# A change to a kernel

A Trainium2 kernel in raw Bass. Each change is traced through the code before it is run; then its result is given, and at the end why.

## The inputs

From the reference program:

~~~python
kernel_name = 'mk_dlrm_tower_d1_rec_r8_a50d77'
~~~

The reference program's inputs, by name, type and shape:

~~~text
dense_ctx: float32 [2048, 16]
ids: int32 [2048, 32]
tbl_0: float32 [125000, 64]
tbl_1: float32 [12500, 64]
tbl_2: float32 [1250, 64]
tbl_3: float32 [12500, 64]
tbl_4: float32 [1000, 64]
tbl_5: float32 [125000, 64]
tbl_6: float32 [12500, 64]
tbl_7: float32 [1000, 64]
tbl_8: float32 [1000, 64]
tbl_9: float32 [1250, 64]
tbl_10: float32 [1250, 64]
tbl_11: float32 [125000, 64]
tbl_12: float32 [1250, 64]
tbl_13: float32 [12500, 64]
tbl_14: float32 [1000, 64]
tbl_15: float32 [1250, 64]
tbl_16: float32 [1000, 64]
tbl_17: float32 [12500, 64]
tbl_18: float32 [1250, 64]
tbl_19: float32 [12500, 64]
tbl_20: float32 [1000, 64]
tbl_21: float32 [12500, 64]
tbl_22: float32 [12500, 64]
tbl_23: float32 [1250, 64]
tbl_24: float32 [1000, 64]
tbl_25: float32 [1250, 64]
tbl_26: float32 [1000, 64]
tbl_27: float32 [1250, 64]
tbl_28: float32 [1000, 64]
tbl_29: float32 [1000, 64]
tbl_30: float32 [1000, 64]
tbl_31: float32 [1000, 64]
W_top1: float32 [512, 512]
b_top1: float32 [512]
W_top2: float32 [512, 256]
b_top2: float32 [256]
W_top3: float32 [256, 1]
L0_rec_W: float32 [496, 64, 64]
~~~

## The kernel

This version passes the check below. Parts that the changes do not touch are left out, as marked.

~~~python
from contextlib import ExitStack
import numpy as np
import concourse.bass as bass
from concourse import mybir
F32 = mybir.dt.float32
U32 = mybir.dt.uint32
ALU = mybir.AluOpType
ACT = mybir.ActivationFunctionType
AXIS = mybir.AxisListType
P = 128
BATCH = 2048
F = 32
D = 64
PAIRS = F // 2
BANK = 512
H1, H2 = 512, 256
WIDE = [128, 384, 512, 512, 512]
BLOCKS = len(WIDE)
FROM = [sum(WIDE[:t]) for t in range(BLOCKS)]
SUBS = [n // P for n in WIDE]
KEPT = 4
KEPT_COLS = KEPT * P
# ... lines 23 to 39 stand in the diff
for n in range(1, PAIRS):
    CHUNK_COL.append(col)
# ... lines 42 to 83 stand in the diff
        pool += 2.5 * SUBS[t]
        landed.append(pool + 2.5)
    def turn(where):
        nonlocal pe, act
        g = len(turned)
        turns.setdefault(where, []).append(g)
        pe = max(pe, landed[g]) + 0.25 + 0.46 * WIDE[g // PAIRS] / BANK
        act = max(act, pe) + 0.2 + WIDE[g // PAIRS] / 1200
        turned.append(pe)
        if g + 1 < BLOCKS * PAIRS:
            land(g + 1)
    def sum_up(where, most):
        nonlocal act
        while to_sum and (len(to_sum) > most or max(act, to_sum[0][2]) < pe):
            t, k, done = to_sum.pop(0)
            act = max(act, done + 0.1) + 0.245 * ACT_SEGS[t]
            acc_done.append(act)
            sums.setdefault(where, []).append((t, k))
    land(0)
# ... lines 103 to 113 stand in the diff
            pe += max(3.412 * WIDE[t - 1] / PARTS[t - 1] / BANK, 1.5) + 0.4
            act = max(act, pe) + 0.2 + WIDE[t - 1] / PARTS[t - 1] / 1200
        def may_turn():
            g = len(turned)
            if g >= BLOCKS * PAIRS:
                return False
# ... lines 120 to 161 stand in the diff
                sum_up((t, i), CSLOTS - 1)
                k = len(acc_done)
                if waiting == CSLOTS:
                    dve += waiting * reduce
                    waiting = 0
                if k:
                    dve = max(dve, acc_done[-1] if len(to_sum) == CSLOTS - 1 else 0)
# ... lines 169 to 178 stand in the diff
            dve += waiting * reduce
            waiting = 0
            if may_turn():
                turn((t, i, 2))
            if b == 0:
                sum_up((t, i), 0)
            pe += 1.706 * WIDE[t if b else max(t - 1, 0)] / BANK + 0.38
            if not crossed:
# ... lines 187 to 210 stand in the diff
                ident_in, sel_in, out):
    ctx = ExitStack()
    with ctx:
        def sb(name, cols, dt=F32):
            return ctx.enter_context(nc.sbuf_tensor(name, [P, cols], dt))
        def ps(name, cols):
            return ctx.enter_context(nc.psum_tensor(name, [P, cols], F32))
        def sem(name):
            return ctx.enter_context(nc.semaphore(name))
        w = sb("w", CHUNK_COL[-1])
        x = sb("x", PAIRS * BANK)
        kept = [sb(f"kept{v}", BANK // P * KEPT_COLS) for v in range(2)]
        raw = sb("raw", RAWS * BANK)
# ... lines 224 to 230 stand in the diff
        w3 = sb("w3", H2 // P)
        b1 = sb("b1", H1 // P)
        b2 = sb("b2", H2 // P)
        h1 = sb("h1", (H1 // P) * BANK)
        ident = sb("ident", P)
        sel = sb("sel", 62)
        idx = sb("idx", BATCH // P * F, U32)
        left = ps("left", RING * 2 * BANK)
        z_sum = ps("z_sum", BANK)
# ... lines 240 to 246 stand in the diff
        gathered = [sem(f"gathered{s}") for s in range(RAWS)]
        slot_free = sem("slot_free")
        x_turned = sem("x_turned")
        x_ready = sem("x_ready")
        mixed_in = sem("mixed_in")
        left_ready = sem("left_ready")
        prods_ready = sem("prods_ready")
        prods_summed = sem("prods_summed")
# ... lines 255 to 260 stand in the diff
        mlp_out = sem("mlp_out")
        mlp_taken = sem("mlp_taken")
        y_out = sem("y_out")
        low, high = slice(0, D), slice(D, P)
        def x_pair(t, k, rows=slice(0, P)):
            return x[rows, k * BANK:k * BANK + WIDE[t]]
        def left_bank(u, a, wide, rows=slice(0, P)):
            c = (u % RING * 2 + a) * BANK
            return left[rows, c:c + wide]
        def left_both(u, wide):
            c = u % RING * 2 * BANK
            return left[:, c:c + 2 * BANK].rearrange("p (a n) -> p a n", a=2)[:, :, 0:wide]
        def prods_both(q, wide):
            c = q % PSLOTS * 2 * BANK
            return prods[:, c:c + 2 * wide].rearrange("p (a n) -> p a n", a=2)
        def cprods_segs(k, first, last):
            c = k % CSLOTS * 2 * BANK
            return cprods[:, c + first * D:c + last * D]
        def cz_cols(t, k):
# ... lines 280 to 285 stand in the diff
        def raw_pair(r):
            return r // (PAIRS - KEPT) * PAIRS + KEPT + r % (PAIRS - KEPT)
        def rows_in(g):
# ... lines 289 to 294 stand in the diff
            v = t % 2 * BANK if c < 2 else 0
            return z[c][rows, v:v + WIDE[t]]
        def h2(t, j):
# ... lines 298 to 308 left out
        @block.sync
        def _(sp):
            early = SUBS[0] * F
# ... lines 312 to 318 stand in the diff
            def dense(t):
                if t >= 1:
                    sp.wait_ge(mlp_out, FIRST_LAYER[t - 1])
                sp.dma_start(z_chunk(t, 2, slice(DENSE_ROW, P)),
                             dense_t[:, FROM[t]:FROM[t] + WIDE[t]]).then_inc(dense_in, 16)
            def result(t):
                sp.wait_ge(mlp_taken, TOPS[t + 1])
                for s in range(SUBS[t]):
                    c = FROM[t] + s * P
                    sp.dma_start(out[:, c:c + P], h1[32 * s:32 * s + 1, 0:P]).then_inc(y_out, 16)
            sp.dma_start(idx[:, 0:early], ids[:, 0:early]).then_inc(idx_in[0], 16)
            for n in range(1, PAIRS):
                c = slice(CHUNK_COL[n - 1], CHUNK_COL[n])
                if n >= 4:
                    sp.wait_ge(x_turned, n - 3)
# ... lines 334 to 341 stand in the diff
                         w_top2.rearrange("(c p) n -> p c n", p=P)).then_inc(top_in, 16)
            sp.dma_start(w3[:, :], w_top3).then_inc(top_in, 16)
            sp.dma_start(b1[:, :], b_top1).then_inc(top_in, 16)
            sp.dma_start(b2[:, :], b_top2).then_inc(top_in, 16)
# ... lines 346 to 353 left out
            sp.wait_ge(y_out, 16 * (BATCH // P))
        @block.gpsimd
        def _(pool):
            for t in range(BLOCKS):
# ... lines 358 to 373 stand in the diff
                                c = r % RAWS * BANK + s * P + h * D
                                rows, landed = raw[:, c:c + D], gathered[r % RAWS]
                            pool.indirect_dma_start(
# ... lines 377 to 382 stand in the diff
            def side_free():
                nonlocal sides
                if sides:
                    what, count = SIDE[sides - 1]
                    if what == X:
# ... lines 388 to 405 stand in the diff
                        c = raw_number(g) % RAWS * BANK + s * P
# ... lines 407 to 417 stand in the diff
                if m is None:
                    pe.wait_ge(x_ready, t * PAIRS + 4 * n + 4)
                    nc.tensor.matmul(left_bank(u, 0, wide, low), w[low, c:c + D],
                                     x_pair(t, 4 * n, low), start=True, stop=True)
                    nc.tensor.matmul(left_bank(u, 0, wide, high), w[high, c + D:c + P],
                                     x_pair(t, 4 * n + 1, high), start=True, stop=True)
                    nc.tensor.matmul(left_bank(u, 1, wide, high), w[low, c + D:c + P],
                                     x_pair(t, 4 * n + 2, low), start=True, stop=True)
                    nc.tensor.matmul(left_bank(u, 1, wide, low), w[high, c:c + D],
                                     x_pair(t, 4 * n + 3, high), start=True, stop=True).then_inc(left_ready, 1)
                    return
                nc.tensor.matmul(left_bank(u, 0, wide), w[low, c:c + P], x_pair(t, m, low), start=True, stop=True)
                nc.tensor.matmul(left_bank(u, 1, wide), w[high, c:c + P], x_pair(t, m, high),
                                 start=True, stop=True).then_inc(left_ready, 1)
            def cross(t, k):
                (n, s), u = far_of(t, k), FAR_DONE[t][k] - 1
                c = CROSS_COL[n]
                if s == 0:
                    if t == 0:
                        pe.wait_ge(w_in[n - 1], 16)
                    pe.wait_ge(x_ready, t * PAIRS + n + 1)
                if u >= RING:
                    pe.wait_ge(prods_ready, u - RING + 1)
                cols = slice(n * BANK + s * P, n * BANK + (s + 1) * P)
# ... lines 442 to 451 stand in the diff
                    for v in range(SUBS[t]):
                        cols = slice(v * P, (v + 1) * P)
# ... lines 454 to 463 stand in the diff
                pe.wait_ge(act_summed, CSTART[t + 1])
                pe.wait_ge(dve_summed, CSTART[t + 1])
                for v in range(SUBS[t]):
# ... lines 467 to 478 stand in the diff
                        pe.wait_ge(dense_in, (t + 1) * 16)
                return nc.tensor.matmul(bank, w1[:, c * H1 + j * P:c * H1 + (j + 1) * P], part(t, h, z_chunk(t, c)),
                                        start=(c == Z_ORDER[0]), stop=(c == Z_ORDER[-1]))
# ... lines 482 to 485 left out
            def layer3(t):
                for c in range(H2 // P):
                    for s in range(SUBS[t]):
                        last = nc.tensor.matmul(side[32 * s:32 * s + 1, 0:P], w3[:, c:c + 1],
# ... lines 490 to 492 left out
            def top(t, o, h):
# ... lines 494 to 497 left out
                if o == MLPS - 1:
                    pe.wait_ge(mlp_taken, TOPS[t + 1] - 1)
                    last = layer3(t)
                else:
                    for k, c in enumerate(Z_ORDER):
                        last = layer1(t, o, c, bank, h) if o < H1 // P else layer2(t, o - H1 // P, k, bank, h)
                last.then_inc(mlp_out, 1)
            def finish(t):
                for j in range(H1 // P):
                    if j % 2 == 0:
                        pe.wait_ge(prods_ready, START[-1] - 2 + j // 2)
# ... lines 509 to 515 stand in the diff
                        last = layer1(t, j, c, tail_bank(j))
                        if c == Z_ORDER[-1]:
                            last.then_inc(mlp_out, 1)
                for j in range(H2 // P):
                    for c in range(H1 // P):
                        pe.wait_ge(mlp_taken, TOPS[t] + c + 1)
                        last = layer2(t, j, c, tail_bank(4 + j))
                    last.then_inc(mlp_out, 1)
                pe.wait_ge(mlp_taken, TOPS[t + 1] - 1)
                layer3(t).then_inc(mlp_out, 1)
            def serve(place):
                for o, h in PIECE_AT.get(place, []):
# ... lines 528 to 545 stand in the diff
                    for r in range(2 * b - 2, 2 * b):
# ... lines 547 to 553 stand in the diff
        def _(act):
            def take_x(g):
                t, n = divmod(g, PAIRS)
                act.wait_ge(x_turned, g + 1)
                if t >= 1:
                    act.wait_ge(prods_ready, USED[t - 1][n])
                nc.scalar.copy(x_pair(t, n), side[:, 0:WIDE[t]]).then_inc(x_ready, 1)
            def sum_cross(t, k):
                n, s = far_of(t, k)
# ... lines 563 to 569 stand in the diff
                for e in range(ACT_SEGS[t]):
                    c = cz_cols(t, k)[e]
                    one = cprods_segs(CSTART[t] + k, e, e + 1)
# ... lines 573 to 579 stand in the diff
                    act.wait_ge(mlp_out, FIRST_LAYER[t - 1])
                rows = slice(0, P if c < 2 else DENSE_ROW)
                nc.scalar.copy(z_chunk(t, c, rows), z_sum[rows, 0:WIDE[t]]).then_inc(z_ready, 1)
            def take_fourth(t):
                act.wait_ge(fourth_turned, t + 1)
# ... lines 585 to 590 stand in the diff
                    if o == 0 and h == 0 and t >= 1:
                        act.wait_ge(y_out, FROM[t] // P * 16)
                    nc.scalar.activation(part(t, h, h1[:, o * BANK:o * BANK + WIDE[t]]), bank, ACT.Relu,
# ... lines 594 to 598 left out
                else:
                    nc.scalar.copy(y(t), bank).then_inc(mlp_taken, 1)
            def serve(place):
                for o, h in PIECE_AT.get(place, []):
# ... lines 603 to 609 stand in the diff
                    sum_cross(t, k)
            act.dma_start(ident[:, :], ident_in).then_inc(consts_in, 16)
            act.dma_start(sel[:, :], sel_in).then_inc(consts_in, 16)
            for t in range(BLOCKS):
# ... lines 614 to 629 stand in the diff
            take_fourth(t)
            take_z(t, SUMMED - 1)
            for j in range(H1 // P):
                take_mlp(t, j, 0, tail_bank(j))
            for j in range(H2 // P):
                take_mlp(t, H1 // P + j, 0, tail_bank(4 + j))
            take_mlp(t, MLPS - 1, 0, made(t, MLPS - 1))
# ... lines 637 to 644 stand in the diff
                if m is None:
# ... lines 646 to 652 stand in the diff
            def cross(t, k):
                (n, s), u, q = far_of(t, k), FAR_DONE[t][k] - 1, CSTART[t] + k
                if q >= CSLOTS:
                    dve.wait_ge(act_summed, q - CSLOTS + 1)
                    dve.wait_ge(dve_summed, q - CSLOTS + 1)
                dve.wait_ge(left_ready, u + 1)
                by = kept[t % 2][:, s * KEPT_COLS:(s + 1) * KEPT_COLS]
                nc.vector.tensor_tensor(cprods_segs(q, 0, SEGS).rearrange("p (a n) -> p a n", a=2),
# ... lines 661 to 672 stand in the diff
                cols, e = cz_cols(t, k), ACT_SEGS[t]
                while e < SEGS:
                    more = next(m for m in range(SEGS - e, 0, -1) if cols[e + m - 1] - cols[e] == m - 1)
                    last = nc.vector.tensor_reduce(
                        cz[:, cols[e]:cols[e] + more],
                        cprods_segs(CSTART[t] + k, e, e + more).rearrange("p (a n) -> p a n", n=D),
                        AXIS.X, ALU.add)
                    e += more
                last.then_inc(dve_summed, 1)
# ... lines 682 to 696 stand in the diff
                sum_cross(*later.pop(0))
# ... lines 698 to 704 stand in the diff
    from concourse.bass_utils import run_bass_kernel_spmd
    w = inputs["L0_rec_W"]
    w_in = inputs["W_top1"]
    w_pairs = np.zeros((P, CHUNK_COL[-1]), w.dtype)
# ... lines 709 to 761 left out
~~~

## The check

Each version is built for the chip and then run in the instruction-level simulator with its race detector on. The run must end, and the outputs must be finite and agree with the reference within bounds. A version can fail by a data race, a semaphore race, a deadlock, NaN or inf, wrong values, a read of memory that it has not written, or a refusal by the build. The simulator fills memory that was never written with NaN and refuses most reads of bytes that still belong to an earlier tile.

## Change 1, to the kernel above

~~~diff
--- before.py
+++ after.py
@@ -23,17 +23,33 @@
 SEGS = 2 * 2 * KEPT
 ACT_SEGS = [12, 12, 12, 12, 12]
 CROSSES = [(PAIRS - KEPT) * s for s in SUBS]
-NEAR, GROUP = [], []
+LAST = BLOCKS - 1
+HELD = PAIRS - KEPT
+MIRRORS = [(m, s) for m in range(KEPT, HELD) for s in range(SUBS[LAST])]
+NEAR, GROUP, late = [], [], []
 for n in range(1, PAIRS):
-    more = [(m, n) for m in (range(n) if n < KEPT else range(KEPT, n))]
-    if n == PAIRS - 1 or n % 4 == 1 and n > 1:
-        more.append((None, 3 if n == PAIRS - 1 else n // 4 - 1))
+    more = [(m, n) for m in (range(n) if n < KEPT else range(KEPT, min(n, HELD)))]
+    if n == HELD - 1:
+        more, late = more[:3], more[3:]
+    if n > HELD:
+        late += [(m, n) for m in range(HELD, n)]
+    if n == HELD + 1:
+        late.append((None, 2))
+    if n % 4 == 1 and 1 < n < HELD:
+        more.append((None, n // 4 - 1))
     NEAR += more
     GROUP += [n] * len(more)
-NEARS = len(NEAR)
-OWN_AT = [NEAR.index((None, g)) for g in range(4)]
-STEPS = [NEARS + c for c in CROSSES]
+LATE = len(NEAR)
+NEAR += late + [(None, 3)]
+GROUP += [PAIRS - 1] * (len(NEAR) - LATE)
+MIRRORED = LATE - 32
+assert all(NEAR[MIRRORED + 8 * k + m - KEPT] == (m, HELD + k) for k in range(4) for m in range(KEPT, HELD))
+NEAR_OF = [[p for p in range(len(NEAR)) if t < LAST or not MIRRORED <= p < LATE] for t in range(BLOCKS)]
+NEARS = [len(steps) for steps in NEAR_OF]
+OWN_AT = [[steps.index(NEAR.index((None, g))) for g in range(4)] for steps in NEAR_OF]
+STEPS = [NEARS[t] + CROSSES[t] + (len(MIRRORS) if t == LAST else 0) for t in range(BLOCKS)]
 START = [sum(STEPS[:t]) for t in range(BLOCKS + 1)]
+NSTART = [sum(NEARS[:t]) for t in range(BLOCKS + 1)]
 CSTART = [sum(CROSSES[:t]) for t in range(BLOCKS + 1)]
 CROSS_COL, NEAR_COL, CHUNK_COL = {}, [], []
 col = 0
@@ -42,42 +58,54 @@
     if n >= KEPT:
         CROSS_COL[n] = col
         col += KEPT_COLS
-    for p in range(NEARS):
+    for p in range(LATE):
         if GROUP[p] == n:
             NEAR_COL.append(col)
             col += P
 CHUNK_COL.append(col)
+for p in range(LATE, len(NEAR)):
+    NEAR_COL.append(col)
+    col += P
+CHUNK_COL.append(col)
+HELD_STEP = CHUNK_COL[HELD] - CHUNK_COL[HELD - 1]
+assert all(NEAR_COL[p + 8] - NEAR_COL[p] == HELD_STEP for p in range(MIRRORED, LATE - 8))
 RING = 3
 PSLOTS = 8
 CSLOTS = 3
 RAWS = 4
-ROUNDS = NEARS // 2
+MSLOTS = RAWS * BANK // (2 * BANK)
+MIRROR_FROM = 34
 BURST = 4
-BURSTS = NEARS // BURST
-CHUNK_ROUNDS = [16, 16, 6]
-SUMMED = len(CHUNK_ROUNDS)
+ROUNDS = [n // 2 for n in NEARS]
+RSTART = [sum(ROUNDS[:t]) for t in range(BLOCKS + 1)]
+BURSTS = [n // BURST for n in NEARS]
+SUMMED = 3
 CHUNKS = SUMMED + 1
-CHUNK_END = [sum(CHUNK_ROUNDS[:c + 1]) for c in range(SUMMED)]
+def row_of(p):
+    return p // 2 // 16, p // 2 % 16
+CHUNK_END = [[sum(row_of(steps[2 * r])[0] <= c for r in range(ROUNDS[t])) for c in range(SUMMED)]
+             for t, steps in enumerate(NEAR_OF)]
+SUMMED_DONE = [[t * SUMMED + c + 1 - (t == LAST and c > 0) for c in range(SUMMED)] for t in range(BLOCKS)]
 DENSE = 16
 DENSE_ROW = P - DENSE
-CROSS_ROWS = [r for r in range(DENSE_ROW) if r % 32 >= 2 * CHUNK_ROUNDS[-1]]
+CROSS_ROWS = [r for r in range(DENSE_ROW) if r % 32 >= 2 * (row_of(len(NEAR) - 1)[1] + 1)]
 Z_ORDER = [0, 1, 3, 2]
 MLPS = H1 // P + H2 // P + 1
 PARTS = [2 if WIDE[t] == BANK and t < BLOCKS - 1 else 1 for t in range(BLOCKS)]
 PIECES = [[(o, h) for o in range(MLPS) for h in range(1 if o == MLPS - 1 else PARTS[t])] for t in range(BLOCKS)]
 TOPS = [sum(len(PIECES[v]) for v in range(t)) for t in range(BLOCKS + 1)]
 FIRST_LAYER = [TOPS[t] + H1 // P * PARTS[t] for t in range(BLOCKS)]
-def chunk_of(r):
-    c = next(c for c in range(SUMMED) if r < CHUNK_END[c])
-    return c, r - (CHUNK_END[c] - CHUNK_ROUNDS[c])
 def schedule():
     order, turns, pieces, cross, sums, waiting = [], {}, {}, {}, {}, 0
     pool, pe, dve, act = 4.0, 0.0, 0.0, 0.0
-    turned, landed, left_done, acc_done, to_sum = [], [], [], [], []
+    turned, landed, left_done, acc_done, to_sum, folded = [], [], [], [], [], []
+    crossed_at = [0] * BLOCKS
     def land(g):
         nonlocal pool
         t, n = divmod(g, PAIRS)
-        if n >= KEPT:
+        if t == LAST and n == HELD:
+            pool = max(pool, crossed_at[t - 1])
+        elif n >= KEPT and (t < LAST or n < HELD):
             r = t * (PAIRS - KEPT) + n - KEPT - RAWS
             if r >= 0:
                 pool = max(pool, turned[r // (PAIRS - KEPT) * PAIRS + KEPT + r % (PAIRS - KEPT)])
@@ -103,11 +131,15 @@
     for t in range(BLOCKS):
         here = []
         order.append(here)
-        near, far, todo = 0, 0, list(PIECES[t - 1]) if t else []
+        near, far, mirror, todo = 0, 0, 0, list(PIECES[t - 1]) if t else []
         crossed = t == 0
-        spread = (BURSTS - 1) / len(todo) if len(todo) > H1 // P + MLPS else 0
+        spread = (BURSTS[t] - 1) / len(todo) if len(todo) > H1 // P + MLPS else 0
         last, since = {}, -9
         reduce = (64 * (SEGS - ACT_SEGS[t]) + 150) / 960
+        last_near = {}
+        for j, p in enumerate(NEAR_OF[t]):
+            for n in range(4 * NEAR[p][1], 4 * NEAR[p][1] + 4) if NEAR[p][0] is None else NEAR[p]:
+                last_near[n] = j
         def make(where):
             nonlocal pe, act
             pieces.setdefault(where, []).append(todo.pop(0))
@@ -120,42 +152,62 @@
             if g // PAIRS == t:
                 return pe > landed[g] + 1
             n = g % PAIRS
-            free = near > OWN_AT[0] if n < KEPT else near == NEARS or near > NEAR.index((n, PAIRS - 1)) \
-                if n < PAIRS - 1 else False
+            free = near > last_near[n]
             return g // PAIRS == t + 1 and free and (n < KEPT or far >= (n - KEPT + 1) * SUBS[t]) \
                 and len(here) > last.get(n, 0) + 3 and pe > landed[g] + 1
         for i in range(STEPS[t]):
             ready = len(turned) - t * PAIRS
-            can_near = near < NEARS and ready > GROUP[near]
+            p = NEAR_OF[t][near] if near < NEARS[t] else None
+            can_near = p is not None and ready > GROUP[p]
             can_far = far < CROSSES[t] and ready > KEPT + far // SUBS[t]
-            due = far * (NEARS - 7) < (near - 7) * CROSSES[t]
-            while not (can_near or can_far) or not can_near and near < NEARS \
+            if t < LAST:
+                due, can_mirror = far * (NEARS[t] - 7) < (near - 7) * CROSSES[t], False
+            else:
+                due = far * MIRROR_FROM < i * 19 if i < MIRROR_FROM else \
+                    (far - 19) * (STEPS[t] - MIRROR_FROM - 8) < (i - MIRROR_FROM) * (CROSSES[t] - 19)
+                can_mirror = mirror < len(MIRRORS) and len(turned) > t * PAIRS + HELD and \
+                    len(landed) == BLOCKS * PAIRS and pe > landed[-1] + 1 and \
+                    mirror * (STEPS[t] - 8 - MIRROR_FROM) < (i - MIRROR_FROM) * len(MIRRORS)
+            while not (can_near or can_far or can_mirror) or not can_near and near < NEARS[t] \
                     and (near < 7 or pe > landed[len(turned)] + 1):
                 while todo and crossed and pe + 1.5 < landed[len(turned)]:
                     make((t, i, 0))
                 turn((t, i, 0))
                 ready += 1
-                can_near = near < NEARS and ready > GROUP[near]
+                can_near = near < NEARS[t] and ready > GROUP[NEAR_OF[t][near]]
                 can_far = far < CROSSES[t] and ready > KEPT + far // SUBS[t]
             since += 1
             sum_up((t, i), CSLOTS)
-            if since == 5 and crossed and todo and near // BURST > spread * (len(PIECES[t - 1]) - len(todo)):
+            done = len(PIECES[t - 1]) - len(todo)
+            if t < LAST and since == 5 and crossed and todo and near // BURST > spread * done:
                 make((t, i, 1))
+            if t == LAST and since == 2 and may_turn():
+                turn((t, i, 1))
+            elif t == LAST and since > 2 and crossed and todo and                     (i - MIRROR_FROM // 2) * len(PIECES[t - 1]) > done * (STEPS[t] - MIRROR_FROM // 2 - 6):
+                make((t, i, 1))
+                since = 0
             u = len(left_done)
             if u >= RING:
                 pe = max(pe, left_done[u - RING])
-            if can_near and not (can_far and due):
+            if can_near and not (can_far and due) and not can_mirror:
                 here.append(near)
-                if NEAR[near][0] is None:
-                    for n in range(4 * NEAR[near][1], 4 * NEAR[near][1] + 4):
-                        last[n] = i
-                else:
-                    last[NEAR[near][0]] = last[NEAR[near][1]] = i
+                m, n = NEAR[p]
+                for k in range(4 * n, 4 * n + 4) if m is None else (m, n):
+                    last[k] = i
                 near += 1
                 pe += 0.853 * WIDE[t] / BANK
                 dve = max(dve, pe + 0.2) + (2 * WIDE[t] + 150) / 960
+            elif can_mirror and not (can_far and due):
+                here.append(NEARS[t] + CROSSES[t] + mirror)
+                pe += 0.853
+                if mirror >= MSLOTS:
+                    dve = max(dve, folded[mirror - MSLOTS])
+                dve = max(dve, pe + 0.2) + 1.22
+                folded.append(max(dve, folded[-1] if folded else 0) + 3.3)
+                left_done.append(dve)
+                mirror += 1
             else:
-                here.append(NEARS + far)
+                here.append(NEARS[t] + far)
                 last[KEPT + far // SUBS[t]] = i
                 far += 1
                 pe += 0.853
@@ -169,10 +221,13 @@
                 dve = max(dve, pe + 0.2) + 1.22
                 to_sum.append((t, far - 1, dve))
                 left_done.append(dve)
+                crossed_at[t] = dve
                 waiting += 1
-            if here[-1] < NEARS:
+            if here[-1] < NEARS[t]:
                 left_done.append(dve)
-            if here[-1] >= NEARS or near % BURST:
+            if t == LAST and i == STEPS[t] - 3:
+                cross[t, i, 3] = True
+            if here[-1] >= NEARS[t] or near % BURST:
                 continue
             b = near // BURST - 1
             since = 0
@@ -187,24 +242,30 @@
                 cross[t, i, 3] = True
                 crossed = True
                 pe += 0.7
-        assert not todo, (t, todo)
+        assert not todo
     sum_up((BLOCKS, 0), 0)
     return order, turns, pieces, cross, sums
 ORDER, TURN_AT, PIECE_AT, CROSS_AT, SUM_AT = schedule()
-NEAR_DONE = [[START[t] + ORDER[t].index(p) + 1 for p in range(NEARS)] for t in range(BLOCKS)]
-FAR_DONE = [[START[t] + ORDER[t].index(NEARS + k) + 1 for k in range(CROSSES[t])] for t in range(BLOCKS)]
-USED = [[max([NEAR_DONE[t][p] for p in range(NEARS)
-              if NEAR[p][0] is None and NEAR[p][1] == n // 4 or NEAR[p][0] is not None and n in NEAR[p]]
+NEAR_DONE = [[START[t] + ORDER[t].index(j) + 1 for j in range(NEARS[t])] for t in range(BLOCKS)]
+FAR_DONE = [[START[t] + ORDER[t].index(NEARS[t] + k) + 1 for k in range(CROSSES[t])] for t in range(BLOCKS)]
+MIRROR_DONE = [START[LAST] + ORDER[LAST].index(NEARS[LAST] + CROSSES[LAST] + k) + 1 for k in range(len(MIRRORS))]
+USED = [[max([NEAR_DONE[t][j] for j, (m, k) in enumerate(NEAR[p] for p in NEAR_OF[t])
+              if m is None and k == n // 4 or m is not None and n in (m, k)]
              + [FAR_DONE[t][k] for k in range(CROSSES[t]) if KEPT + k // SUBS[t] == n])
-         for n in range(PAIRS)] for t in range(BLOCKS)]
+         for n in range(PAIRS)] for t in range(LAST)]
 PLACES = [(t, i, w) for t in range(BLOCKS) for i in range(STEPS[t]) for w in range(4)]
-X, MLP, FOURTH = range(3)
+X, MLP, FOURTH, SECOND = range(4)
 SIDE = []
+SECOND_AT = (LAST, STEPS[LAST] - 3, 3)
 for place in PLACES:
     SIDE += [(MLP, TOPS[place[0] - 1] + PIECES[place[0] - 1].index(piece) + 1) for piece in PIECE_AT.get(place, [])]
     SIDE += [(X, g + 1) for g in TURN_AT.get(place, [])]
-    SIDE += [(FOURTH, place[0])] if place in CROSS_AT else []
+    if place in CROSS_AT:
+        SIDE.append((SECOND, 1) if place == SECOND_AT else (FOURTH, place[0]))
 SIDE.append((FOURTH, BLOCKS))
+def mirror_row(m, a):
+    p = MIRRORED + m - KEPT
+    return 32 * (2 * (p % 2) + a) + 2 * row_of(p)[1]
 def far_of(t, k):
     return KEPT + k // SUBS[t], k % SUBS[t]
 def dlrm_kernel(nc, ids, tables, w_pairs, dense_t, w_top1, b_top1, w_top2, b_top2, w_top3,
@@ -224,7 +285,7 @@
         mixed = sb("mixed", 2 * BANK)
         prods = sb("prods", PSLOTS * 2 * BANK)
         cprods = sb("cprods", CSLOTS * 2 * BANK)
-        cz = sb("cz", 2 * BANK)
+        cz = sb("cz", 3 * BANK)
         z = [sb(f"z{c}", (2 if c < 2 else 1) * BANK) for c in range(CHUNKS)]
         w1 = sb("w1", CHUNKS * H1)
         w2 = sb("w2", (H1 // P) * H2)
@@ -240,7 +301,7 @@
         side = ps("side", BANK)
         idx_in = [sem(f"idx_in{v}") for v in range(2)]
         consts_in = sem("consts_in")
-        w_in = [sem(f"w_in{n}") for n in range(1, PAIRS)]
+        w_in = [sem(f"w_in{n}") for n in range(1, PAIRS + 1)]
         top_in = sem("top_in")
         dense_in = sem("dense_in")
         kept_in = [[sem(f"kept_in{v}{n}") for n in range(KEPT)] for v in range(2)]
@@ -255,6 +316,9 @@
         cz_clear = sem("cz_clear")
         act_summed = sem("act_summed")
         dve_summed = sem("dve_summed")
+        mirror_summed = sem("mirror_summed")
+        second_turned = sem("second_turned")
+        second_ready = sem("second_ready")
         fourth_turned = sem("fourth_turned")
         fourth_ready = sem("fourth_ready")
         z_ready = sem("z_ready")
@@ -280,6 +344,11 @@
             n, s = far_of(t, k)
             return [s * P + r for r in CROSS_ROWS[SEGS * (n - KEPT):SEGS * (n - KEPT + 1)]] if n < 8 else \
                 [BANK + s * P + SEGS * (n - 8) + e for e in range(SEGS)]
+        def held_rows(s):
+            return kept[1 - LAST % 2][:, s * KEPT_COLS:(s + 1) * KEPT_COLS]
+        def mprods(k):
+            c = k % MSLOTS * 2 * BANK
+            return raw[:, c:c + 2 * BANK]
         def raw_number(g):
             t, n = divmod(g, PAIRS)
             return t * (PAIRS - KEPT) + n - KEPT
@@ -289,6 +358,8 @@
             t, n = divmod(g, PAIRS)
             if n < KEPT:
                 return sum(2 * SUBS[v] * 16 for v in range(t % 2, t + 1, 2))
+            if t == LAST and n >= HELD:
+                return sum(2 * SUBS[v] * 16 for v in range(1 - t % 2, t, 2)) + 2 * SUBS[t] * 16
             r = raw_number(g)
             return sum(2 * SUBS[k // (PAIRS - KEPT)] * 16 for k in range(r % RAWS, r + 1, RAWS))
         def z_chunk(t, c, rows=slice(0, P)):
@@ -312,7 +383,8 @@
             def mix(t, g):
                 sp.wait_ge(x_ready, t * PAIRS + 4 * g + 4)
                 if t or g:
-                    sp.wait_ge(prods_ready, NEAR_DONE[t if g else t - 1][OWN_AT[g - 1]])
+                    v = t if g else t - 1
+                    sp.wait_ge(prods_ready, NEAR_DONE[v][OWN_AT[v][g - 1]])
                 for rows, a, k, of in ((low, 0, 0, high), (high, 0, 1, low), (high, 1, 2, high), (low, 1, 3, low)):
                     sp.dma_start(mixed[rows, a * BANK:a * BANK + WIDE[t]],
                                  x_pair(t, 4 * g + k, of)).then_inc(mixed_in, 16)
@@ -334,8 +406,11 @@
                 sp.dma_start(w[:, c], w_pairs[:, c]).then_inc(w_in[n - 1], 16)
                 if n == 4:
                     sp.dma_start(idx[:, early:], ids[:, early:]).then_inc(idx_in[1], 16)
-                if n in (8, 11, 15):
-                    mix(0, (8, 11, 15).index(n))
+                if n in (8, 11):
+                    mix(0, (8, 11).index(n))
+            c = slice(CHUNK_COL[-2], CHUNK_COL[-1])
+            sp.dma_start(w[:, c], w_pairs[:, c]).then_inc(w_in[PAIRS - 1], 16)
+            mix(0, 2)
             sp.dma_start(w1[:, :].rearrange("p (c n) -> p c n", c=CHUNKS),
                          w_top1.rearrange("(c p) n -> p c n", p=P)).then_inc(top_in, 16)
             sp.dma_start(w2[:, :].rearrange("p (c n) -> p c n", c=H1 // P),
@@ -358,16 +433,22 @@
                 if t < 2:
                     pool.wait_ge(idx_in[t], 16)
                 for n in range(PAIRS):
-                    r = raw_number(t * PAIRS + n)
+                    r, held = raw_number(t * PAIRS + n), t == LAST and n >= HELD
                     if n == 0 and t >= 2:
                         pool.wait_ge(prods_ready, FAR_DONE[t - 2][-1])
+                    elif held:
+                        if n == HELD:
+                            pool.wait_ge(prods_ready, FAR_DONE[t - 1][-1])
                     elif n >= KEPT and r >= RAWS:
                         pool.wait_ge(x_turned, raw_pair(r - RAWS) + 1)
                     pool.sem_inc(slot_free, 1)
                     for h in range(2):
                         for s in range(SUBS[t]):
                             i = (FROM[t] // P + s) * F + 2 * n + h
-                            if n < KEPT:
+                            if held:
+                                c = (n - HELD) * P + h * D
+                                rows, landed = held_rows(s)[:, c:c + D], kept_in[1 - t % 2][n - HELD]
+                            elif n < KEPT:
                                 c = s * KEPT_COLS + n * P + h * D
                                 rows, landed = kept[t % 2][:, c:c + D], kept_in[t % 2][n]
                             else:
@@ -377,6 +458,20 @@
                                 rows, None, tables[2 * n + h],
                                 bass.IndirectOffsetOnAxis(ap=idx[:, i:i + 1], axis=0),
                             ).then_inc(landed, 16)
+            for k, (m, s) in enumerate(MIRRORS):
+                pool.wait_ge(prods_ready, MIRROR_DONE[k])
+                v = mprods(k).rearrange("p (e n) -> p e n", n=D)
+                n = D // 2
+                while n > 1:
+                    nc.gpsimd.tensor_tensor(v[:, :, 0:n], v[:, :, 0:n], v[:, :, n:2 * n], ALU.add)
+                    n //= 2
+                for a in range(2):
+                    half = mprods(k)[:, a * BANK:(a + 1) * BANK].rearrange("p (k h n) -> p k h n", k=4, h=2)
+                    q, c = divmod(mirror_row(m, a), 32)
+                    q = 2 * BANK + s * P + 32 * q
+                    to = cz[:, q:q + 32].rearrange("p (k q) -> p k q", k=4)[:, :, c:c + 2]
+                    last = nc.gpsimd.tensor_tensor(to, half[:, :, :, 0], half[:, :, :, 1], ALU.add)
+                last.then_inc(mirror_summed, 1)
         @block.tensor
         def _(pe):
             sides = 0
@@ -388,18 +483,25 @@
                         pe.wait_ge(x_ready, count)
                     elif what == MLP:
                         pe.wait_ge(mlp_taken, count)
+                    elif what == SECOND:
+                        pe.wait_ge(second_ready, count)
                     else:
                         pe.wait_ge(fourth_ready, count)
                 sides += 1
             def turn(g):
                 t, n = divmod(g, PAIRS)
-                if n < KEPT:
+                held = t == LAST and n >= HELD
+                if held:
+                    pe.wait_ge(kept_in[1 - t % 2][n - HELD], rows_in(g))
+                elif n < KEPT:
                     pe.wait_ge(kept_in[t % 2][n], rows_in(g))
                 else:
                     pe.wait_ge(gathered[raw_number(g) % RAWS], rows_in(g))
                 side_free()
                 for s in range(SUBS[t]):
-                    if n < KEPT:
+                    if held:
+                        rows = held_rows(s)[:, (n - HELD) * P:(n - HELD + 1) * P]
+                    elif n < KEPT:
                         c = s * KEPT_COLS + n * P
                         rows = kept[t % 2][:, c:c + P]
                     else:
@@ -407,11 +509,12 @@
                         rows = raw[:, c:c + P]
                     last = nc.tensor.transpose(side[:, s * P:(s + 1) * P], rows, ident[:, :])
                 last.then_inc(x_turned, 1)
-            def near(t, p):
-                (m, n), c, wide, u = NEAR[p], NEAR_COL[p], WIDE[t], NEAR_DONE[t][p] - 1
-                if p == 0 or GROUP[p] > GROUP[p - 1]:
+            def near(t, j):
+                p = NEAR_OF[t][j]
+                (m, n), c, wide, u = NEAR[p], NEAR_COL[p], WIDE[t], NEAR_DONE[t][j] - 1
+                if p == 0 or GROUP[p] > GROUP[p - 1] or p == LATE:
                     if t == 0:
-                        pe.wait_ge(w_in[GROUP[p] - 1], 16)
+                        pe.wait_ge(w_in[GROUP[p] - 1 if p < LATE else PAIRS - 1], 16)
                     pe.wait_ge(x_ready, t * PAIRS + GROUP[p])
                 if u >= RING:
                     pe.wait_ge(prods_ready, u - RING + 1)
@@ -442,10 +545,23 @@
                 nc.tensor.matmul(left_bank(u, 0, BANK), x[low, cols], w[low, c:c + KEPT_COLS], start=True, stop=True)
                 nc.tensor.matmul(left_bank(u, 1, BANK), x[high, cols], w[high, c:c + KEPT_COLS],
                                  start=True, stop=True).then_inc(left_ready, 1)
+            def mirror(t, k):
+                (m, s), u = MIRRORS[k], MIRROR_DONE[k] - 1
+                c = CHUNK_COL[HELD - 1]
+                pe.wait_ge(x_ready, t * PAIRS + m + 1)
+                pe.wait_ge(prods_ready, u - RING + 1)
+                cols = slice(m * BANK + s * P, m * BANK + (s + 1) * P)
+                weights = w[:, c:c + 4 * HELD_STEP].rearrange("p (k n) -> p k n", k=4)
+                c = NEAR_COL[MIRRORED + m - KEPT] - c
+                for a, half in ((0, low), (1, high)):
+                    last = nc.tensor.matmul(left_bank(u, a, BANK).rearrange("p (k n) -> p k n", k=4), x[half, cols],
+                                            weights[half, :, c:c + P], start=True, stop=True)
+                last.then_inc(left_ready, 1)
             def reduce(t, r):
-                c, s = chunk_of(r)
-                if s == 0 and t * SUMMED + c >= 1:
-                    pe.wait_ge(z_ready, t * SUMMED + c)
+                steps = NEAR_OF[t][2 * r:2 * r + 2]
+                c, s = row_of(steps[0])
+                if s == 0 and SUMMED_DONE[t][c] > 1:
+                    pe.wait_ge(z_ready, SUMMED_DONE[t][c] - 1)
                 if c == 2 and s == 0:
                     pe.wait_ge(act_summed, CSTART[t] + (8 - KEPT) * SUBS[t])
                     pe.wait_ge(dve_summed, CSTART[t] + (8 - KEPT) * SUBS[t])
@@ -454,10 +570,10 @@
                         nc.tensor.matmul(z_sum[:, cols], cz[:, cols], ident[:, :], start=(v == 0), stop=False)
                 pe.wait_ge(prods_ready, NEAR_DONE[t][2 * r + 1])
                 for g in range(4):
-                    moving = prods_both(t * NEARS + 2 * r + g // 2, WIDE[t])[:, g % 2, :]
+                    moving = prods_both(NSTART[t] + 2 * r + g // 2, WIDE[t])[:, g % 2, :]
                     last = nc.tensor.matmul(z_sum[32 * g:32 * g + 32, 0:WIDE[t]],
                                             sel[:, 30 - 2 * s:62 - 2 * s], moving,
-                                            start=(s == 0 and c < 2), stop=(s == CHUNK_ROUNDS[c] - 1))
+                                            start=(s == 0 and c < 2), stop=(r + 1 == CHUNK_END[t][c]))
                 last.then_inc(prods_summed, 1)
             def fourth(t):
                 side_free()
@@ -467,12 +583,21 @@
                     last = nc.tensor.transpose(side[:, v * P:(v + 1) * P],
                                                cz[:, BANK + v * P:BANK + (v + 1) * P], ident[:, :])
                 last.then_inc(fourth_turned, 1)
+            def second():
+                side_free()
+                pe.wait_ge(mirror_summed, len(MIRRORS))
+                for v in range(SUBS[LAST]):
+                    last = nc.tensor.transpose(side[:, v * P:(v + 1) * P],
+                                               cz[:, 2 * BANK + v * P:2 * BANK + (v + 1) * P], ident[:, :])
+                last.then_inc(second_turned, 1)
             def layer1(t, j, c, bank, h=0):
                 if j == 0 and h == 0:
                     if c == 0 and t == 0:
                         pe.wait_ge(top_in, 16 * 5)
-                    if c < SUMMED:
-                        pe.wait_ge(z_ready, t * SUMMED + c + 1)
+                    if t == LAST and c == 1:
+                        pe.wait_ge(second_ready, 1)
+                    elif c < SUMMED:
+                        pe.wait_ge(z_ready, SUMMED_DONE[t][c])
                     else:
                         pe.wait_ge(fourth_ready, t + 1)
                     if c == 2:
@@ -509,7 +634,7 @@
                     for c in Z_ORDER[:2]:
                         layer1(t, j, c, tail_bank(j))
                 fourth(t)
-                for r in range(ROUNDS - BURST // 2, ROUNDS):
+                for r in range(ROUNDS[t] - BURST // 2, ROUNDS[t]):
                     reduce(t, r)
                 for c in Z_ORDER[2:]:
                     for j in range(H1 // P):
@@ -528,18 +653,23 @@
                     top(place[0] - 1, o, h)
                 for g in TURN_AT.get(place, []):
                     turn(g)
-                if place in CROSS_AT:
+                if place == SECOND_AT:
+                    second()
+                elif place in CROSS_AT:
                     fourth(place[0] - 1)
             pe.wait_ge(consts_in, 32)
             for t in range(BLOCKS):
                 for i, k in enumerate(ORDER[t]):
                     for place in range(2):
                         serve((t, i, place))
-                    if k >= NEARS:
-                        cross(t, k - NEARS)
-                        continue
-                    near(t, k)
-                    if k % BURST != BURST - 1:
+                    if k >= NEARS[t] + CROSSES[t]:
+                        mirror(t, k - NEARS[t] - CROSSES[t])
+                    elif k >= NEARS[t]:
+                        cross(t, k - NEARS[t])
+                    else:
+                        near(t, k)
+                    if k >= NEARS[t] or k % BURST != BURST - 1:
+                        serve((t, i, 3))
                         continue
                     serve((t, i, 2))
                     b = k // BURST
@@ -547,7 +677,7 @@
                         if r >= 0:
                             reduce(t, r)
                         elif t >= 1:
-                            reduce(t - 1, r + ROUNDS)
+                            reduce(t - 1, r + ROUNDS[t - 1])
                     serve((t, i, 3))
             finish(BLOCKS - 1)
         @block.scalar
@@ -563,7 +693,7 @@
                 if t == 0 and k == 0:
                     act.wait_ge(cz_clear, 1)
                 if t >= 1 and s == 0 and n == KEPT:
-                    act.wait_ge(prods_summed, (t - 1) * ROUNDS + CHUNK_END[1] + 1)
+                    act.wait_ge(prods_summed, RSTART[t - 1] + CHUNK_END[t - 1][1] + 1)
                 if t >= 1 and s == 0 and n == 8:
                     act.wait_ge(fourth_turned, t)
                 act.wait_ge(prods_ready, FAR_DONE[t][k])
@@ -573,7 +703,7 @@
                     last = nc.scalar.activation(one, one, ACT.Copy, accum_out=cz[:, c:c + 1])
                 last.then_inc(act_summed, 1)
             def take_z(t, c):
-                act.wait_ge(prods_summed, t * ROUNDS + CHUNK_END[c])
+                act.wait_ge(prods_summed, RSTART[t] + CHUNK_END[t][c])
                 if c < 2 and t >= 2:
                     act.wait_ge(mlp_out, TOPS[t - 1])
                 if c == 2 and t >= 1:
@@ -585,6 +715,10 @@
                 if t >= 1:
                     act.wait_ge(mlp_out, FIRST_LAYER[t - 1])
                 nc.scalar.copy(z_chunk(t, CHUNKS - 1), side[:, 0:WIDE[t]]).then_inc(fourth_ready, 1)
+            def take_second():
+                act.wait_ge(second_turned, 1)
+                act.wait_ge(mlp_out, TOPS[LAST - 1])
+                nc.scalar.copy(z_chunk(LAST, 1), side[:, 0:WIDE[LAST]]).then_inc(second_ready, 1)
             def take_mlp(t, o, h, bank):
                 act.wait_ge(mlp_out, TOPS[t] + PIECES[t].index((o, h)) + 1)
                 if o < H1 // P:
@@ -603,7 +737,9 @@
                     take_mlp(place[0] - 1, o, h, made(place[0] - 1, o))
                 for g in TURN_AT.get(place, []):
                     take_x(g)
-                if place in CROSS_AT:
+                if place == SECOND_AT:
+                    take_second()
+                elif place in CROSS_AT:
                     take_fourth(place[0] - 1)
             def sum_up(where):
                 for t, k in SUM_AT.get(where, []):
@@ -614,16 +750,17 @@
                 for i, k in enumerate(ORDER[t]):
                     for place in range(2):
                         serve((t, i, place))
-                    if k >= NEARS or k % BURST != BURST - 1:
+                    if k >= NEARS[t] or k % BURST != BURST - 1:
                         sum_up((t, i))
+                        serve((t, i, 3))
                         continue
                     b = k // BURST
                     serve((t, i, 2))
                     sum_up((t, i))
                     if b == 0 and t >= 1:
                         take_z(t - 1, SUMMED - 1)
-                    elif 2 * b in CHUNK_END:
-                        take_z(t, CHUNK_END.index(2 * b))
+                    elif 2 * b in CHUNK_END[t][:2]:
+                        take_z(t, CHUNK_END[t].index(2 * b))
                     serve((t, i, 3))
             t = BLOCKS - 1
             sum_up((BLOCKS, 0))
@@ -637,8 +774,9 @@
         @block.vector
         def _(dve):
             later = []
-            def near(t, p):
-                (m, n), wide, u, q = NEAR[p], WIDE[t], NEAR_DONE[t][p] - 1, t * NEARS + p
+            def near(t, j):
+                p = NEAR_OF[t][j]
+                (m, n), wide, u, q = NEAR[p], WIDE[t], NEAR_DONE[t][j] - 1, NSTART[t] + j
                 if q >= PSLOTS:
                     dve.wait_ge(prods_summed, (q - PSLOTS) // 2 + 1)
                 dve.wait_ge(left_ready, u + 1)
@@ -646,7 +784,7 @@
                     dve.wait_ge(mixed_in, (t * 4 + n + 1) * 4 * 16)
                     by = mixed[:, :].rearrange("p (a n) -> p a n", a=2)[:, :, 0:wide]
                 else:
-                    if p == 0 or GROUP[p] > GROUP[p - 1]:
+                    if p == 0 or GROUP[p] > GROUP[p - 1] or p >= LATE:
                         dve.wait_ge(x_ready, t * PAIRS + n + 1)
                     by = x_pair(t, n).rearrange("p (a n) -> p a n", a=1).to_broadcast([P, 2, wide])
                 nc.vector.tensor_tensor(prods_both(q, wide), left_both(u, wide), by, ALU.mult).then_inc(prods_ready, 1)
@@ -661,12 +799,24 @@
                                         left_both(u, BANK),
                                         by.rearrange("p (a n) -> p a n", a=1).to_broadcast([P, 2, BANK]),
                                         ALU.mult).then_inc(prods_ready, 1)
+            def mirror(t, k):
+                (m, s), u = MIRRORS[k], MIRROR_DONE[k] - 1
+                if k == 0:
+                    for n in range(HELD, PAIRS):
+                        dve.wait_ge(kept_in[1 - t % 2][n - HELD], rows_in(t * PAIRS + n))
+                    dve.wait_ge(x_turned, t * PAIRS + HELD)
+                if k >= MSLOTS:
+                    dve.wait_ge(mirror_summed, k - MSLOTS + 1)
+                dve.wait_ge(left_ready, u + 1)
+                nc.vector.tensor_tensor(mprods(k).rearrange("p (a n) -> p a n", a=2), left_both(u, BANK),
+                                        held_rows(s).rearrange("p (a n) -> p a n", a=1).to_broadcast([P, 2, BANK]),
+                                        ALU.mult).then_inc(prods_ready, 1)
             def sum_cross(t, k):
                 n, s = far_of(t, k)
                 if t == 0 and k == 0:
                     dve.wait_ge(cz_clear, 1)
                 if t >= 1 and s == 0 and n == KEPT:
-                    dve.wait_ge(prods_summed, (t - 1) * ROUNDS + CHUNK_END[1] + 1)
+                    dve.wait_ge(prods_summed, RSTART[t - 1] + CHUNK_END[t - 1][1] + 1)
                 if t >= 1 and s == 0 and n == 8:
                     dve.wait_ge(fourth_turned, t)
                 dve.wait_ge(prods_ready, FAR_DONE[t][k])
@@ -682,15 +832,17 @@
             nc.vector.memset(cz[:, 0:BANK], 0.0).then_inc(cz_clear, 1)
             for t in range(BLOCKS):
                 for k in ORDER[t]:
-                    if k < NEARS:
+                    if k < NEARS[t]:
                         near(t, k)
+                    elif k >= NEARS[t] + CROSSES[t]:
+                        mirror(t, k - NEARS[t] - CROSSES[t])
                     else:
                         if len(later) == CSLOTS:
                             while later:
                                 sum_cross(*later.pop(0))
-                        cross(t, k - NEARS)
-                        later.append((t, k - NEARS))
-                    if k < NEARS and k % BURST == BURST - 1:
+                        cross(t, k - NEARS[t])
+                        later.append((t, k - NEARS[t]))
+                    if k < NEARS[t] and k % BURST == BURST - 1:
                         while later:
                             sum_cross(*later.pop(0))
             while later:
@@ -698,7 +850,7 @@
 def pair_number(i, j):
     return i * (F - 1) - i * (i - 1) // 2 + (j - i - 1)
 def z_row(p, a):
-    c, s = chunk_of(p // 2)
+    c, s = row_of(p)
     return c * P + 32 * (2 * (p % 2) + a) + 2 * s
 def kernel(**inputs):
     import concourse.bacc as bacc
~~~

### Trace

1. The diff in order.
- Tables: NEAR, GROUP, LATE, MIRRORED and MIRRORS; NEARS, ROUNDS and CHUNK_END become per block; an extra `CHUNK_COL`.
- `schedule()`: a mirror step kind and new pacing for block 4.
- `cz` grows by 512 columns; one more `w_in`, and `mirror_summed`, `second_turned`, `second_ready`.
- SP: a late weight chunk, and `mix(0, 2)` moved behind it.
- Pool: pairs 12..15 of block 4 gathered into `kept[1]`; new folding adds on `raw` into `cz`.
- PE: `mirror`, `second`, late waits. ACT: `take_second`. DVE: `mirror`.

2. Tables by hand. Groups 1..3 give 6 steps, 5 gives 2 (8), 6 gives 2 (10), 7 gives 3 (13), 8 gives 4 (17), 9 gives 6 (23), 10 gives 6 (29), 11 gives 3 (32), and 12..15 give 8 each (64). LATE = 64 and MIRRORED = 32. Late holds 4+1+1+2+3 entries plus (None, 3), so 76 in all, the old count. Steps 32..63 are (m, 12+k) with m = 4..11, and both asserts hold. Chunks 12..15 are each 512+1024 = 1536 columns, which is HELD_STEP. Block 4 has 44 near, 48 cross and 32 mirror steps: 124.

3. Space. In bytes per partition: w 63488, x 32768, kept 16384, raw 8192, mixed 4096, prods 32768, cprods 12288, cz 6144, z 12288, w1 8192, w2 4096, h1 8192, ident 512, sel 248, idx 2048, small 32. The sum is 211736, against about 212,800. It fits by about 1,000 bytes. PSUM is unchanged: 6+1+1 banks.

4. Chunk 1 of block 4 has no near rounds. CHUNK_END[4] = [16, 16, 22] and SUMMED_DONE[4] = [13, 13, 14]. ACT runs `take_z(4, 0)` at b = 8, since `.index(16)` gives 0, raising z_ready from 12 to 13. PE at r = 16 has c = 2, s = 0 and waits for 13. The tail takes rounds 20 and 21, and `take_z(4, 2)` waits for RSTART+22. Counts agree.

5. Is every byte of `cz[:, 1024:1536]` written before `second()` transposes it? The memset covers only the first 512 columns. For p = 32..39, p%2 and a choose one of four 32-column groups, the row 0..3 gives c = 0, 2, 4, 6, and k strides 8 with two halves. That is 4*4*4*2 = 128 columns per s, with s = 0..3. `pe.wait_ge(mirror_summed, len(MIRRORS))` covers all 32. No NaN remains.

6. Mirror values. PE computes x[batch] against four weight blocks at stride 1536, giving [128, 4, 128]; DVE multiplies by `held_rows(s)`, laid out (n-12)*128 + h*64. Pool folds 64 to 32, 16, 8, 4, 2, and then element 0 plus element 1. The target column is 2*row + h, as `sel` places it. Same values transposed.

7. Held gathers. `kept[1]` was last used by block 3. Pool waits for `FAR_DONE[t - 1][-1]`, the last DVE reader; PE's turns of it lie before that in PE order. rows_in = (6+8)*16 + 8*16 = 352, with earlier waits at or below 224 already passed. The semaphore use is clean.

8. Could PE turn pair 12 of block 4 while block 3 still owes crosses? Pool would never gather and PE would hang. In block 3, last_near[12] = 75 from (None, 3), so near must be 76. At near = 75, far = 47 gives 47*69 = 3243 < 68*48 = 3264, which is due, so cross 48 goes first. That hang is excluded.

9. `mprods` reuses `raw`. MSLOTS = 2. DVE waits for x_turned 4*16+12 = 76, the turn of the last raw pair. For k >= 2 it waits for mirror_summed k-1. Pool waits for MIRROR_DONE[k]. Both directions are ordered.

10. Is each mirror issued before PE stops at place (4, 121, 3)? Mirror 31 is allowed from 31*82 < (i-34)*32, so i >= 114; cross 47 from i >= 114. Near steps stop at 32 until all 16 pairs are turned, so even a late start, after at most about 80 steps, leaves over 40 steps with mirrors ahead of near. On pace at i = 116 there are 48 cross, 32 mirror and 36 near, leaving 8 near. Neither a hang nor an empty choice appears. Pieces: the thirteenth needs i > 110, so `todo` empties.

11. Side bank. SIDE takes (SECOND, 1) at that place, and PE and ACT both serve place 3 after non-burst steps. `take_second` waits for TOPS[3] before writing z[1] half 0, last used by block 2. Layer 1 waits for second_ready. Closed.

12. SP. The late chunk precedes `mix(0, 2)`, which waits for x_ready 12 and own step 22, needing only `mix(0, 1)`. PE waits for w_in[15] at p == LATE, and DVE waits for x_ready n+1 on each late step but (None, 2) and (None, 3). The later mix and result order stands in left-out lines.

13. The Pool folds are five in-place adds with no wait between them. DVE waits for its own `prods_ready` before reducing, so does Pool need one? The Trainium skill's GPSIMD Engine Reference says core k starts instruction N+1 once its share of N is finished, and calls stale only a read of partitions another core wrote. Here each core reads its own 16 partitions, so the page's hazard is absent. Whether the race detector draws the same distinction is the residual doubt. The final adds read what the same cores wrote, and the last one carries the increment.

14. Operands. Pool's new adds touch only SBUF fp32; the mirror matmul moves 4*128 = 512 columns into one bank with K = 64; `USED` is read only up to block 3.

15. Forecast: no certain fault was found. The riskiest access is the Pool chain over `raw`, closed by per-core ordering and by the `mirror_summed` and `prods_ready` waits. A race report there is the likeliest failure; a pass is expected.

Verdict before the run: it passes the check (chance of passing: 71 in 100).

### Result

The version failed with a data race.

~~~text
RaceCondition: Single-core race (core 0)
READ(raw) without proper synchronization with prior op WRITE(raw) which is Pool instruction #518, but this READ is only synchronized with Pool instructions through #4.
Prior Instruction I-1914 :  PL TensorTensor wait:S[prods_ready]>=485 out=[dt.float32@raw_set:[[2048, 128], [64, 16], [1, 32]]] in=[dt.float32@raw_set:[[2048, 128], [64, 16], [1, 32]], dt.float32@raw_set+32:[[2048, 128], [64, 16], [1, 32]]] op=AluOpType.add 
Current Instruction I-1915 :  PL TensorTensor out=[dt.float32@raw_set:[[2048, 128], [64, 16], [1, 16]]] in=[dt.float32@raw_set:[[2048, 128], [64, 16], [1, 16]], dt.float32@raw_set+16:[[2048, 128], [64, 16], [1, 16]]] op=AluOpType.add 
~~~

## Trying a fix

The message names two consecutive Pool adds. I-1914 waits for `prods_ready` 485 and writes 32 elements in each of 16 segments of `raw`. I-1915 reads the first 16 and the next 16 of those, and it carries no wait. They are the `n = 32` and `n = 16` turns of the `while n > 1` loop that the change adds. The detector holds that read ordered only behind Pool instructions through #4, while the write is #518. Step 13 saw this chain but let program order close it. The turns 8, 4 and 2 and the two final adds into `cz` read their predecessor's output in the same way. A repair can give every fold a completion increment and a Pool wait before the next reader. A separate semaphore leaves the `mirror_summed` counts of DVE and PE unchanged.

~~~diff
--- before.py
+++ after.py
@@ -318,4 +318,5 @@
         dve_summed = sem("dve_summed")
         mirror_summed = sem("mirror_summed")
+        fold_done = sem("fold_done")
         second_turned = sem("second_turned")
         second_ready = sem("second_ready")
@@ -459,4 +460,5 @@
                                 bass.IndirectOffsetOnAxis(ap=idx[:, i:i + 1], axis=0),
                             ).then_inc(landed, 16)
+            folds = 0
             for k, (m, s) in enumerate(MIRRORS):
                 pool.wait_ge(prods_ready, MIRROR_DONE[k])
@@ -464,5 +466,8 @@
                 n = D // 2
                 while n > 1:
-                    nc.gpsimd.tensor_tensor(v[:, :, 0:n], v[:, :, 0:n], v[:, :, n:2 * n], ALU.add)
+                    nc.gpsimd.tensor_tensor(v[:, :, 0:n], v[:, :, 0:n], v[:, :, n:2 * n],
+                                            ALU.add).then_inc(fold_done, 1)
+                    folds += 1
+                    pool.wait_ge(fold_done, folds)
                     n //= 2
                 for a in range(2):
~~~

Each of the five folds now completes before the next one reads, and the fifth before both final adds, which read `raw` and write disjoint columns of `cz`. The count rises to 5 * 32 = 160, Pool alone raises and awaits it, and every wait follows its own increment, so it can neither deadlock nor race. One semaphore is added and no memory. The remaining risk is a second fault that the first one hid, in the schedule of block 4 or in left-out lines. Chance of passing: 85 in 100.

The patched version passed the check.

The run confirms that a completion wait behind each fold clears the report. It tests no fold's wait alone, and the patched version was not run on a chip. The patch cures the fault, and a Q7 core can no longer run ahead into the next fold. One wording is wrong: of "the two final adds", the second reads the last fold's output, not its predecessor's. `mirror_summed` could carry the waits instead, with its counts rescaled.

## Why change 1 failed

The race detector does not take Pool queue order as ordering a read after a write, even on the same partitions; the message shows this. Before the change, the printed Pool lines only gathered rows, and none read what another had written.

Harm on a chip is unclear. All operands start at partition 0, so each core rereads its own partitions. The GPSIMD page measures staleness across cores, and it separates data pushed from data landed.

The trace in hindsight. Step 13 went wrong. It reached the right lines and asked the right question, then closed it with "so the page's hazard is absent". That took a measured hazard between different cores for a promise about one core, and let a chip argument outweigh the race detector, which the step itself left only as a residual doubt. Step 15 repeated this by calling the chain "closed by per-core ordering and by the `mirror_summed` and `prods_ready` waits". Those two semaphores order DVE against Pool; neither stands between two folds.

The printed code showed the gap: of the adds on Pool, only the last one of each mirror carries an increment, `last.then_inc(mirror_summed, 1)`. The same kernel makes DVE wait with `dve.wait_ge(prods_ready, FAR_DONE[t][k])` before reducing products that DVE itself wrote, a contrast the step noticed and then set aside.

The counts in steps 3, 7 and 8 hold on recounting: 211736 bytes, the `rows_in` value 352, and 3243 < 3264. So do the 124 steps of the last block in step 2.

To carry over. When a change adds a chain of Pool instructions in which one reads what an earlier one wrote, look for a completion increment that covers the write and a wait for it before the read, or an explicit drain between them. A hazard measured between different cores is no proof that this race detector accepts queue order when the partitions are the same.
